# A change to a kernel

A Trainium2 kernel in raw Bass. Each change is traced through the code before it is run; then its result is given, and at the end why.

## The inputs

The reference program's inputs, by name, type and shape:

~~~text
L0_attn_x: float32 [8, 256, 128]
L0_attn_wq: float32 [1024, 128]
L0_attn_w_kv_down: float32 [64, 128]
L0_attn_w_k_up: float32 [1024, 64]
L0_attn_w_v_up: float32 [1024, 64]
L0_attn_wo: float32 [128, 1024]
L0_ffn_gate_w: float32 [128, 8]
L0_ffn_gate_b: float32 [8]
L0_ffn_w1: float32 [8, 128, 512]
L0_ffn_b1: float32 [8, 512]
L0_ffn_w2: float32 [8, 512, 128]
L0_ffn_b2: float32 [8, 128]
~~~

## The kernel

This version passes the check below. Parts that the changes do not touch are left out, as marked.

~~~python
from contextlib import ExitStack
import numpy as np
import concourse.bass as bass
from concourse import mybir
F32 = mybir.dt.float32
F32R = mybir.dt.float32r
BF16 = mybir.dt.bfloat16
I32 = mybir.dt.int32
U32 = mybir.dt.uint32
ALU = mybir.AluOpType
ACT = mybir.ActivationFunctionType
X_AXIS = mybir.AxisListType.X
P = 128
B, S, C = 8, 256, 128
NT = B * S // P
TPB = S // P
H, HD = 16, 64
HALF = HD // 2
LAT = 64
NG = 4
HPG = H // NG
NP = H // 2
NI = 2 * NG
E, FF = 8, 512
FB = FF // P
TOP_K = 2
NR = NT + E - 2
B1W = E * FF // P
BW = B1W + E * C // P
LN_EPS = 1e-5
NEG = -1e30
SW = P + S
def host_constants():
    f = np.float32
    inv = (f(1.0) / f(10000.0) ** (np.arange(0, HD, 2, dtype=f) / f(HD))).astype(f)
    ang = np.arange(S, dtype=f)[None, :] * np.tile(inv, HPG)[:, None]
# ... lines 37 to 49 left out
def wait(eng, s, v):
    if not isinstance(v, int) or v > 0:
        eng.wait_ge(s, v)
def build(nc, x, wqT, w_down, w_downT, w_kupT, w_vup, woT, gate_w, gate_b, w1, b1, w2, b2,
          c_rot, c_ident, c_mask, c_before, c_expert, c_excl, c_incl, c_tile, out):
    with ExitStack() as ctx:
        def sb(name, shape, dt=F32):
            return ctx.enter_context(nc.sbuf_tensor(name, shape, dt))
        def sem(name):
            return ctx.enter_context(nc.semaphore(name))
        bank = [ctx.enter_context(nc.psum_tensor(f"bank{i}", [P, 512], F32)) for i in range(8)]
        s_bank, t_bank, j_bank, o_bank, y_bank = bank[0:2], bank[2:4], bank[4:6], bank[6], bank[7]
        sorted_x = nc.dram_tensor("sorted_x", [NR * P, C], F32).ap()
        sorted_g = nc.dram_tensor("sorted_g", [NR * P, C], F32).ap()
        ident = sb("ident", [P, P])
        mask = sb("mask", [P, SW])
        x_sb = sb("x_sb", [P, NT, C])
        xn = sb("xn", [P, NT, C])
        gate = xn
        xnT_h = sb("xnT_h", [P, NT * P], F32R)
        xnT_l = sb("xnT_l", [P, NT * P], F32R)
        rot = sb("rot", [P, 2, 2 * S])
# ... lines 72 to 76 left out
        lat_all = sb("lat_all", [P, 2, NT, LAT], F32R)
# ... lines 78 to 83 left out
        b2_sb = sb("b2_sb", [3, E * C], BF16)
        rot_out = sb("rot_out", [P, 2, 2, 2 * S])
        staged = sb("staged", [P, 2, 2, 2, S])
        qk_sb = sb("qk_sb", [P, 2, NP, S])
        masked = sb("masked", [P, 2, SW])
        negmax = sb("negmax", [P, 2, 2])
        rowsum = sb("rowsum", [P, 2, 2])
        rden = sb("rden", [P, 2, 2])
        pexp = sb("pexp", [P, 2, SW])
        probs = sb("probs", [P, 2, SW])
        probsT = sb("probsT", [P, 2, 2, SW], F32R)
        lat = sb("lat", [P, 2, 2, 3 * LAT], F32R)
        ctxT = sb("ctxT", [P, NP, S])
        y_keep = sb("y_keep", [P, 4, C])
        gated = sb("gated", [P, 2, C])
        res = sb("res", [P, 2, C])
        def start_tensors():
            with ExitStack() as ph:
                t = {}
                for name, shape, dt in (
                        ("wq_in", [P, H * HD], F32), ("wdn", [LAT, C], F32), ("wdnT", [C, LAT], F32),
                        ("wdnT_h", [C, LAT], F32R), ("wdnT_l", [C, LAT], F32R),
                        ("wkup", [LAT, H * HD], F32), ("wv_sb", [P, NP, LAT], F32), ("wo_sb", [P, NP, C], F32),
                        ("gw", [C, E], F32), ("gw_h", [C, E], F32R), ("gw_l", [C, E], F32R), ("gb", [P, E], F32),
                        ("cex", [P, NT, E], F32), ("cexcl", [P, E, E], F32), ("cincl", [P, E, E], F32),
                        ("ctile", [1, NR, E], F32), ("cbef", [P, P], F32), ("cbef16", [P, P], BF16),
                        ("halfneg", [P, NT], F32), ("zeros", [P, C], F32),
                        ("st6", [P, NT, 6], F32), ("mv", [P, NT, 2], F32), ("veps", [P, NT], F32),
                        ("rstd", [P, NT], F32), ("lg", [P, NT, E], F32), ("top", [P, NT, E], F32),
                        ("topi", [P, NT, E], U32), ("topf", [P, NT, 2], F32), ("estar", [P, NT], F32),
                        ("hot", [P, NT, E], F32), ("hot16", [P, NT, E], BF16), ("cnt_i", [P, E], I32),
                        ("tiles_i", [P, E], I32), ("tiles_f", [P, E], F32), ("prod", [P, 2, E, E], F32),
                        ("excl", [P, E], F32), ("incl", [P, E], F32), ("base", [P, E], F32),
                        ("rank", [P, NT, E], F32), ("rank2", [P, NT, E], F32), ("posf", [P, NT], F32),
                        ("cmp", [1, NR, E], F32), ("tef", [1, NR], F32),
                        ("bias_in", [P, BW], F32), ("bias_rest", [P, 2, BW], F32), ("bias_parts", [P, 3, BW], BF16)):
                    t[name] = ph.enter_context(nc.sbuf_tensor(name, shape, dt))
                return t
        T = start_tensors()
# ... lines 123 to 163 left out
        proj_done = sem("proj_done")
        rope_done = sem("rope_done")
        staged_ready = sem("staged_ready")
# ... lines 167 to 170 left out
        rden_ready = sem("rden_ready")
        probs_ready = sem("probs_ready")
# ... lines 173 to 175 left out
        pv_done = sem("pv_done")
        ctx_ready = sem("ctx_ready")
        lat_ready = sem("lat_ready")
        y_done = sem("y_done")
        y_read = sem("y_read")
        res_ready = sem("res_ready")
        out_done = sem("out_done")
# ... lines 183 to 191 left out
        e_done = sem("e_done")
        z_ready = sem("z_ready")
        g_ready = sem("g_ready")
        g_out = sem("g_out")
        g_in = sem("g_in")
        NC_IN = 7
        rows = (slice(0, P), slice(P, SW))
        def program(eng, start, body, experts):
            start()
            body(0, False)
            experts()
            body(1, False)
            with eng.Fori(2, B - 1) as b:
                body(b, False)
            body(B - 1, True)
        def over_tile_pairs(eng, pair):
            pair(0)
            with eng.Fori(1, NR // 2) as m:
                pair(2 * m)
        def early(b):
            return isinstance(b, int) and b < 2
        block = ctx.enter_context(nc.Block())
        @block.sync
        def _(sp):
            def place(b, g):
                sp.wait_ge(staged_ready, NI * b + 2 * g + 2)
                sp.sem_inc(store_turn, 1)
                wait(sp, scores_done, H * b + HPG * (g + 1) - H)
                for hh in range(HPG):
                    for half in range(2):
                        to = HD * (hh % 2) + HALF * half
                        sp.dma_start(qk_sb[to:to + HALF, :, 2 * g + hh // 2, :],
                                     staged[HALF * hh:HALF * (hh + 1), g % 2, half]).then_inc(qk_in[g], 16)
            def start():
                sp.sem_inc(out_done, 16)
                xv = x.rearrange("b (n p) c -> p (b n) c", p=P)
                def rows_in(q):
                    n = slice(q * NT // 4, (q + 1) * NT // 4)
                    sp.dma_start(x_sb[:, n, :], xv[:, n, :]).then_inc(x_in[q], 16)
                rows_in(0)
                sp.dma_start(T["wdn"][:], w_down).then_inc(wk_in, 16)
                sp.dma_start(T["wkup"][:], w_kupT).then_inc(wk_in, 16)
                sp.dma_start(T["wq_in"][:], wqT).then_inc(wq_in, 16)
                sp.dma_start(ident[:], c_ident).then_inc(id_in, 16)
                sp.dma_start(rot[:], c_rot).then_inc(m_in, 16)
                for q in range(1, 4):
                    rows_in(q)
# ... lines 239 to 257 left out
                for i in range(3):
                    sp.dma_start(b1_sb[i:i + 1, :].rearrange("a (p f) -> a p f", f=B1W),
                                 T["bias_parts"][:, i, 0:B1W]).then_inc(fb_spread, 16)
                    sp.dma_start(b2_sb[i:i + 1, :].rearrange("a (p f) -> a p f", p=P),
                                 T["bias_parts"][:, i, B1W:BW]).then_inc(fb_spread, 16)
            def store(b):
                ov = out.rearrange("b (n p) c -> b p n c", p=P)[bass.ds(b, 1)].rearrange("a p n c -> (a p) n c")
                sp.dma_start(ov, res[:]).then_inc(out_done, 16)
            def body(b, last):
                if not last:
                    for g in range(NG):
                        place(b + 1, g)
                if not early(b):
                    sp.wait_ge(res_ready, b - 1)
                    sp.sem_inc(store_turn, 1)
                    store(b)
                if last:
                    for k in range(2):
                        sp.wait_ge(res_ready, B - 1 + k)
                        store(k)
            def experts():
                sp.wait_ge(scattered, 16 * NT)
                def pair(j):
                    for i in range(2):
                        wait(sp, xsT_done, j + i - 1)
                        sp.dma_start(xs[:, i, :], sorted_x[bass.ds((j + i) * P, P), :]).then_inc(xs_in[i], 16)
                over_tile_pairs(sp, pair)
                for q in range(2):
                    n = slice(q * NR // 2, (q + 1) * NR // 2)
                    sp.wait_ge(g_ready, q + 1)
                    sp.dma_start(sorted_g.rearrange("(j p) c -> p j c", p=P)[:, n, :], z[:, n, :]).then_inc(g_out, 16)
            program(sp, start, body, experts)
            sp.wait_ge(out_done, 16 * B + 16)
        @block.gpsimd
        def _(pool):
            def rotated(b, n):
                pool.wait_ge(rope_done, NI * b + n + 1)
                g = n // 2
                if g >= 2:
                    pool.wait_ge(qk_in[g - 2], 128 * b + 128)
                else:
                    wait(pool, qk_in[g + 2], 128 * b)
                pool.tensor_tensor(staged[:, g % 2, :, n % 2, :], rot_out[:, n % 2, :, 0:S], rot_out[:, n % 2, :, S:2 * S],
                                   op=ALU.add).then_inc(staged_ready, 1)
            def scale(b, h):
                pool.wait_ge(rden_ready, H * b + h + 1)
                wait(pool, probsT_done, H * b + h - 1)
                pool.sem_inc(scale_turn, 1)
                for i, c in enumerate(rows):
                    m = pool.tensor_scalar(probs[:, h % 2, c], pexp[:, h % 2, c], rden[:, h % 2, i:i + 1], 1.0,
                                           ALU.mult, ALU.mult)
                m.then_inc(probs_ready, 1)
            def scatter(n):
                if n == 0:
                    pool.wait_ge(zero_out, 16)
                    pool.wait_ge(pos_ready, 1)
                pool.indirect_dma_start(
                    out=sorted_x, out_offset=bass.IndirectOffsetOnAxis(ap=pos[:, n:n + 1], axis=0),
                    in_=xn[:, n, :], in_offset=None).then_inc(scattered, 16)
            def gather(n):
                if n == 0:
                    pool.wait_ge(scattered, 16 * NT)
                    pool.wait_ge(g_out, 32)
                pool.indirect_dma_start(
                    out=gate[:, n, :], out_offset=None, in_=sorted_g,
                    in_offset=bass.IndirectOffsetOnAxis(ap=pos[:, n:n + 1], axis=0)).then_inc(g_in, 16)
            def start():
                pool.memset(T["zeros"][:], 0.0).then_inc(zero_ready, 1)
                pool.memset(mask[:, P:2 * P], 0.0)
                pool.memset(lat[:].bitcast(F32), 0.0)
                pool.memset(T["halfneg"][:], -0.5).then_inc(zero_ready, 1)
                pool.wait_ge(zero_ready, 2)
                for q in range(4):
                    n = slice(q * NT // 4, (q + 1) * NT // 4)
                    pool.wait_ge(var_ready, q + 1)
                    pool.tensor_tensor(T["rstd"][:, n], T["veps"][:, n], T["halfneg"][:, n],
                                       op=ALU.pow).then_inc(rstd_ready, 1)
                    if q < 2:
                        for n in (2 * q, 2 * q + 1):
                            rotated(0, n)
                for n in range(4, NI):
                    rotated(0, n)
            def body(b, last):
                for h in range(H):
                    if not early(b):
                        if h + 1 < H:
                            scale(b, h + 1)
                        elif not last:
                            scale(b + 1, 0)
                    elif h == H - 1 and b == 1:
                        scale(2, 0)
                    if h % 2 == 0 and h > 0 and not last:
                        rotated(b + 1, h // 2 - 1)
                    if early(b) and h >= 4:
                        for n in ((2 * h - 8, 2 * h - 7) if h < 8 else (h,)):
                            (scatter, gather)[b](n)
                if not last:
                    rotated(b + 1, NI - 1)
            program(pool, start, body, lambda: None)
        @block.vector
        def _(dve):
            step = [0]
            def then(ins):
                step[0] += 1
                ins.then_inc(dve_step, 1)
                dve.wait_ge(dve_step, step[0])
            def rotate(b, n):
                dve.wait_ge(proj_done, NI * b + n + 1)
                wait(dve, staged_ready, NI * b + n - 1)
                for r in range(2):
                    m = dve.tensor_tensor(rot_out[:, n % 2, r, :], j_bank[n % 2][:], rot[:, r, :], op=ALU.mult)
                m.then_inc(rope_done, 1)
            def row_max(b, h):
                for i, c in enumerate(rows):
                    t = dve.tensor_tensor_reduce(masked[:, h % 2, c], s_bank[h % 2][:, c], mask[:, c], -1.0, -NEG * 1e8,
                                                 ALU.add, ALU.min, negmax[:, h % 2, i:i + 1])
                t.then_inc(masked_ready, 1)
            def denominators(b, h, ahead=True):
                dve.wait_ge(exp_done, H * b + h + 1)
                if ahead:
                    dve.wait_ge(scores_done, H * b + h + 3)
                dve.reciprocal(rden[:, h % 2, :], rowsum[:, h % 2, :]).then_inc(rden_ready, 1)
            def scale(b, h):
                dve.wait_ge(rden_ready, H * b + h + 1)
                wait(dve, probsT_done, H * b + h - 1)
                for i, c in enumerate(rows):
                    m = dve.tensor_scalar(probs[:, h % 2, c], pexp[:, h % 2, c], rden[:, h % 2, i:i + 1], None, ALU.mult)
                m.then_inc(probs_ready, 1)
            def probs_low(b, h):
                dve.wait_ge(probsT_high, H * b + h + 1)
                dve.tensor_tensor(probsT[:, h % 2, 1, :], t_bank[h % 2][:, 0:SW], probsT[:, h % 2, 0, :].bitcast(F32),
                                  op=ALU.subtract).then_inc(probsT_ready, 1)
            def stats(q):
                dve.wait_ge(x_in[q], 16)
                n4 = range(q * NT // 4, (q + 1) * NT // 4)
                for n in n4:
                    last = dve.bn_stats(T["st6"][:, n, :], x_sb[:, n, :])
                then(last)
                for n in n4:
                    last = dve.bn_aggr(T["mv"][:, n, :], T["st6"][:, n, :])
                then(last)
                n = slice(q * NT // 4, (q + 1) * NT // 4)
                dve.tensor_scalar(T["veps"][:, n], T["mv"][:, n, 1], LN_EPS, None, ALU.add).then_inc(var_ready, 1)
            def normalise(q):
                dve.wait_ge(rstd_ready, q + 1)
                for n in range(q * NT // 4, (q + 1) * NT // 4):
                    dve.tensor_scalar(xn[:, n, :], x_sb[:, n, :], T["mv"][:, n, 0:1], T["rstd"][:, n:n + 1],
                                      ALU.subtract, ALU.mult).then_inc(xn_ready, 1)
            def turned_low(q):
                dve.wait_ge(xT_high, q + 1)
                c = slice(q * 512, (q + 1) * 512)
                dve.tensor_tensor(xnT_l[:, c], bank[q][:], xnT_h[:, c].bitcast(F32), op=ALU.subtract).then_inc(xT_low, 1)
# ... lines 410 to 427 left out
            def route_place():
# ... lines 429 to 446 left out
                then(dve.tensor_reduce(T["tef"][:], T["cmp"][:], X_AXIS, ALU.add))
                dve.tensor_scalar(tile_e[:], T["tef"][:], float(E - 1), None, ALU.min).then_inc(tile_ready, 1)
            def split_biases():
                parts, rest = T["bias_parts"], T["bias_rest"]
# ... lines 451 to 456 left out
            def start():
                def weight_low(n, lo, hi, whole, k):
                    dve.wait_ge(wsplit_high, n + 1)
                    dve.scalar_tensor_tensor(out=lo, in0=whole, scalar=k, in1=hi.bitcast(F32), op0=ALU.mult,
                                             op1=ALU.subtract).then_inc(wsplit_low, 1)
                dve.memset(ones16[:], 1.0).then_inc(hot_ready, 1)
                stats(0)
                normalise(0)
                weight_low(0, wq_l[:], wq_h[:], T["wq_in"][:], HD ** -0.5)
                for q in range(2):
                    dve.wait_ge(wk_high, q + 1)
                    c = slice(q * 512, (q + 1) * 512)
                    dve.tensor_tensor(wk_l[:, c], bank[4 + q][:], wk_h[:, c].bitcast(F32),
                                      op=ALU.subtract).then_inc(wk_low, 1)
                turned_low(0)
                dve.wait_ge(m_in, 48)
                for n in range(2):
                    rotate(0, n)
                for q in range(1, 4):
                    stats(q)
                    normalise(q)
                    for n in (2 * q, 2 * q + 1):
                        rotate(0, n)
                    turned_low(q)
                weight_low(1, T["wdnT_l"][:], T["wdnT_h"][:], T["wdnT"][:], 1.0)
                weight_low(2, T["gw_l"][:], T["gw_h"][:], T["gw"][:], 1.0)
                for q in range(2):
                    dve.wait_ge(lat_high, q + 1)
                    n = slice(q * NT // 2, (q + 1) * NT // 2)
                    dve.tensor_tensor(lat_all[:, 1, n, :], bank[2 + q][:].rearrange("p (n l) -> p n l", l=LAT),
                                      lat_all[:, 0, n, :].bitcast(F32), op=ALU.subtract).then_inc(lat_low, 1)
                dve.wait_ge(zero_ready, 2)
                for h in range(3):
                    dve.wait_ge(scores_done, h + 1)
                    if h == 2:
                        dve.wait_ge(exp_done, 1)
                    row_max(0, h)
                dve.wait_ge(c_in, 16 * NC_IN)
                dve.tensor_copy(T["cbef16"][:], T["cbef"][:]).then_inc(hot_ready, 1)
                denominators(0, 0, ahead=False)
                scale(0, 0)
            def body(b, last):
                for h in range(H):
                    if h + 1 < H:
                        denominators(b, h + 1, ahead=(h + 3 < H or not last))
                    elif not last:
                        denominators(b + 1, 0)
                    if h + 3 < H:
                        row_max(b, h + 3)
                    elif not last:
                        row_max(b + 1, h + 3 - H)
                    if early(b) and (h + 1 < H or b == 0):
                        scale(b + (h + 1) // H, (h + 1) % H)
                    if h == 0:
                        wait(dve, pv_done, H * b)
                        dve.tensor_copy(lat[:, :, :, LAT:2 * LAT],
                                        lat_all[:, :, bass.ds(2 * b, 2), :].bitcast(F32)).then_inc(lat_ready, 1)
                    probs_low(b, h)
                    if h % 2 == 0 and h > 0 and not last:
                        rotate(b + 1, h // 2 - 1)
                    if isinstance(b, int) and b == 0 and h < 4:
                        (route_top, route_index, split_biases, route_place)[h]()
                if not last:
                    rotate(b + 1, NI - 1)
                dve.wait_ge(y_done, b + 1)
                if early(b):
                    dve.tensor_copy(y_keep[:, 2 * b:2 * b + 2, :].rearrange("p n c -> p (n c)"),
                                    y_bank[:, 0:2 * C]).then_inc(y_read, 1)
                else:
                    dve.wait_ge(g_in, 16 * NT)
                    dve.wait_ge(out_done, 16 * b - 16)
                    dve.tensor_tensor(gated[:].rearrange("p n c -> p (n c)"), y_bank[:, 0:2 * C],
                                      gate[:, bass.ds(2 * b, 2), :].rearrange("p n c -> p (n c)"),
                                      op=ALU.mult).then_inc(y_read, 1)
                    dve.wait_ge(y_read, b + 1)
                    dve.tensor_tensor(res[:], gated[:], x_sb[:, bass.ds(2 * b, 2), :], op=ALU.add).then_inc(res_ready, 1)
                if last:
                    for k in range(2):
                        dve.tensor_tensor(y_keep[:, 2 * k:2 * k + 2, :], y_keep[:, 2 * k:2 * k + 2, :],
                                          gate[:, 2 * k:2 * k + 2, :], op=ALU.mult).then_inc(y_read, 1)
                        dve.wait_ge(y_read, B + k + 1)
                        dve.wait_ge(out_done, 16 * (B - 1 + k))
                        dve.tensor_tensor(res[:], y_keep[:, 2 * k:2 * k + 2, :], x_sb[:, 2 * k:2 * k + 2, :],
                                          op=ALU.add).then_inc(res_ready, 1)
            def experts():
                def pair(j):
                    dve.wait_ge(xsT_done, j + 2)
                    wait(dve, h_done, j)
                    dve.tensor_copy(xsT[:].rearrange("p i n -> p (i n)"), bank[0][:, 0:2 * P]).then_inc(xsT_ready, 2)
                    for i in range(2):
                        dve.wait_ge(hidT_done, j + i + 1)
                        wait(dve, e_done, j + i - 1)
                        dve.tensor_copy(hidT[:, i].rearrange("p k n -> p (k n)"), t_bank[i][:]).then_inc(hidT_ready, 1)
                    for i in range(2):
                        dve.wait_ge(e_done, j + i + 1)
                        dve.tensor_scalar(z[:, bass.ds(j + i, 1), :].rearrange("p a c -> p (a c)"), bank[6 + i][:, 0:C],
                                          float(TOP_K), None, ALU.mult).then_inc(z_ready, 1)
                over_tile_pairs(dve, pair)
            program(dve, start, body, experts)
        @block.scalar
        def _(act):
            def exponentials(b, h):
                act.wait_ge(masked_ready, H * b + h + 1)
                wait(act, probs_ready, H * b + h - 1)
                for i, c in enumerate(rows):
                    e = act.activation(pexp[:, h % 2, c], masked[:, h % 2, c], ACT.Exp, bias=negmax[:, h % 2, i:i + 1],
                                       scale=-1.0, accum_out=rowsum[:, h % 2, i:i + 1])
                e.then_inc(exp_done, 1)
            def probs_high(b, h):
                act.wait_ge(probsT_done, H * b + h + 1)
                wait(act, pv_done, H * b + h - 1)
                act.copy(probsT[:, h % 2, 0, :], t_bank[h % 2][:, 0:SW]).then_inc(probsT_high, 1)
            def ctx_out(b, p):
                act.wait_ge(pv_done, H * b + 2 * p + 2)
                if p == 0:
                    wait(act, y_done, b)
                act.copy(ctxT[:, p, :], o_bank[:, 0:S]).then_inc(ctx_ready, 1)
            def start():
                act.wait_ge(wq_in, 16)
                act.mul(wq_h[:], T["wq_in"][:], HD ** -0.5).then_inc(wsplit_high, 1)
                act.wait_ge(wk_done, 1)
                for q in range(2):
                    act.copy(wk_h[:, q * 512:(q + 1) * 512], bank[4 + q][:]).then_inc(wk_high, 1)
                for q in range(4):
                    act.wait_ge(xT_done, q + 1)
                    act.copy(xnT_h[:, q * 512:(q + 1) * 512], bank[q][:]).then_inc(xT_high, 1)
                act.wait_ge(w_in, 48)
                act.copy(T["wdnT_h"][:], T["wdnT"][:]).then_inc(wsplit_high, 1)
                act.wait_ge(c_in, 16 * NC_IN)
                act.copy(T["gw_h"][:], T["gw"][:]).then_inc(wsplit_high, 1)
                act.wait_ge(vo_done, 1)
                for q in range(2):
                    act.copy(vo_sb[:, 4 * q:4 * q + 4, :].rearrange("p n c -> p (n c)"), bank[6 + q][:]).then_inc(vo_ready, 1)
                for q in range(2):
                    act.wait_ge(lat_done, q + 1)
                    n = slice(q * NT // 2, (q + 1) * NT // 2)
                    act.copy(lat_all[:, 0, n, :], bank[2 + q][:].rearrange("p (n l) -> p n l", l=LAT)).then_inc(lat_high, 1)
                for h in range(2):
                    exponentials(0, h)
            def body(b, last):
                for h in range(H):
                    if h + 2 < H:
                        exponentials(b, h + 2)
                    elif not last:
                        exponentials(b + 1, h + 2 - H)
                    probs_high(b, h)
                    if h % 2 == 0 and h > 0:
                        ctx_out(b, h // 2 - 1)
                ctx_out(b, NP - 1)
            def experts():
                def pair(j):
                    for i in range(2):
                        act.wait_ge(h_done, j + i + 1)
                        wait(act, hidT_done, j + i - 1)
                        act.activation(hid[:, i, :], j_bank[i][:], ACT.Gelu).then_inc(hid_ready, 1)
                over_tile_pairs(act, pair)
                for q in range(2):
                    n = slice(q * NR // 2, (q + 1) * NR // 2)
                    act.wait_ge(z_ready, (q + 1) * NR // 2)
                    act.activation(z[:, n, :], z[:, n, :], ACT.Silu).then_inc(g_ready, 1)
            program(act, start, body, experts)
        @block.tensor
        def _(pe):
            def split_matmul(o, lhs, rhs, start=True, stop=True):
                (lh, ll), (rh, rl) = lhs, rhs
                pe.matmul(o, lh, rh, start=start, stop=False)
                pe.matmul(o, lh, rl, start=False, stop=False)
                return pe.matmul(o, ll, rh, start=False, stop=stop)
            def project(b, n):
                g, w = n // 2, ((wq_h, wq_l), (wk_h, wk_l))[n % 2]
                wait(pe, rope_done, NI * b + n - 1)
                for half in range(2):
                    c = slice((2 * g + half) * P, (2 * g + half + 1) * P)
                    m = split_matmul(j_bank[n % 2][:, half * S:(half + 1) * S], [v[:, c] for v in w],
                                     [v[:, bass.ds(b * S, S)] for v in (xnT_h, xnT_l)])
                m.then_inc(proj_done, 1)
            def scores(b, h):
                r, p = slice(HD * (h % 2), HD * (h % 2) + HD), h // 2
                if h % HPG == 0:
                    pe.wait_ge(qk_in[h // HPG], 128 * b + 128)
                wait(pe, masked_ready, H * b + h - 1)
                pe.matmul(s_bank[h % 2][:, 0:P], qk_sb[r, 0, p, 0:P], qk_sb[r, 1, p, 0:P], start=True, stop=True)
                pe.matmul(s_bank[h % 2][:, P:SW], qk_sb[r, 0, p, P:S], qk_sb[r, 1, p, :],
                          start=True, stop=True).then_inc(scores_done, 1)
            def turn(b, h):
                pe.wait_ge(probs_ready, H * b + h + 1)
                wait(pe, probsT_ready, H * b + h - 1)
                for k in range(3):
                    t = pe.transpose(t_bank[h % 2][:, k * P:(k + 1) * P], probs[:, h % 2, k * P:(k + 1) * P], ident[:])
                t.then_inc(probsT_done, 1)
            def values(b, h):
                if h == 0:
                    pe.wait_ge(lat_ready, b + 1)
                if h % 2 == 0:
                    wait(pe, ctx_ready, NP * b + h // 2)
                pe.wait_ge(probsT_ready, H * b + h + 1)
                c = slice(LAT, 3 * LAT) if h % 2 == 0 else slice(0, 2 * LAT)
                split_matmul(o_bank[:, 0:S], [lat[:, k, 0, c] for k in range(2)],
                             [probsT[:, h % 2, k, 0:S] for k in range(2)], start=(h % 2 == 0), stop=False)
                split_matmul(o_bank[:, P:S], [lat[:, k, 1, c] for k in range(2)],
                             [probsT[:, h % 2, k, S:SW] for k in range(2)], start=False,
                             stop=(h % 2 == 1)).then_inc(pv_done, 1)
            def output(b, p):
                if p == 0:
                    wait(pe, y_read, b)
                pe.wait_ge(ctx_ready, NP * b + p + 1)
                for i in range(2):
                    m = pe.matmul(y_bank[:, i * C:(i + 1) * C], ctxT[:, p, i * P:(i + 1) * P], vo_sb[:, p, :],
                                  start=(p == 0 and i == 0), stop=(p == NP - 1), skip_group_check=True)
                if p == NP - 1:
                    m.then_inc(y_done, 1)
# ... lines 668 to 672 left out
            def count_tokens():
                hot16 = T["hot16"]
                pe.wait_ge(hot_ready, 3)
                pe.matmul(y_bank[:, 0:NT * E], T["cbef16"][:], hot16[:].rearrange("p n e -> p (n e)"),
                          start=True, stop=False, skip_group_check=True)
                for n in range(NT - 1):
                    pe.matmul(y_bank[:, (n + 1) * E:NT * E].rearrange("p (n e) -> p n e", e=E), ones16[:],
                              hot16[:, n:n + 1, :].broadcast_to([P, NT - 1 - n, E]),
                              start=False, stop=(n == NT - 2), skip_group_check=True)
                for n in range(NT):
                    m = pe.matmul(y_bank[:, 256:256 + E], ones16[:], hot16[:, n, :], start=False, stop=(n == NT - 1),
                                  skip_group_check=True)
                m.then_inc(cnt_done, 1)
# ... lines 686 to 721 left out
            def body(b, last):
                for h in range(H):
                    if h + 3 < H:
                        scores(b, h + 3)
                    elif not last:
                        scores(b + 1, h + 3 - H)
                    if isinstance(b, int) and b == 0 and h == 0:
                        pe.wait_ge(lat_low, 2)
                    turn(b, h)
                    if h > 0:
                        values(b, h - 1)
                    first = isinstance(b, int) and b == 0
                    if first and h == 2:
                        count_tokens()
                    if first and h == 7:
                        pe.wait_ge(pos_ready, 1)
                        for p in range(3):
                            output(b, p)
                    elif h % 2 and h >= (9 if first else 3):
                        output(b, h // 2 - 1)
                    if h % 2 and not last and h < H - 1:
                        project(b + 1, h // 2)
                values(b, H - 1)
                if not last:
                    project(b + 1, NI - 1)
                output(b, NP - 1)
            def experts():
                pe.wait_ge(fb_spread, 96)
                pe.wait_ge(f_in, 16 * (1 + FB))
                pe.wait_ge(tile_ready, 1)
                pe.wait_ge(masked_ready, H + 3)
                pe.wait_ge(rope_done, 2 * NI)
                pe.wait_ge(y_read, 1)
                def pair(j):
                    e = [pe.value_load(tile_e[0:1, bass.ds(j + i, 1)], min_val=0, max_val=E - 1) for i in range(2)]
                    for i in range(2):
                        wait(pe, xs_in[i], j * 8 + 16)
                        wait(pe, xsT_ready, j)
                        pe.transpose(bank[0][:, i * P:(i + 1) * P], xs[:, i, :], ident[:]).then_inc(xsT_done, 1)
                    for i in range(2):
                        pe.wait_ge(xsT_ready, j + 2)
                        wait(pe, hid_ready, j + i - 1)
                        pe.matmul(j_bank[i][:], ones16[0:3, :], b1_sb[:, bass.ds(e[i] * FF, FF)], start=True, stop=False)
                        pe.matmul(j_bank[i][:], xsT[:, i, :], w1_sb[:, bass.ds(e[i] * FF, FF)],
                                  start=False, stop=True).then_inc(h_done, 1)
                    for i in range(2):
                        pe.wait_ge(hid_ready, j + i + 1)
                        wait(pe, hidT_ready, j + i - 1)
                        for k in range(FB):
                            t = pe.transpose(t_bank[i][:, k * P:(k + 1) * P], hid[:, i, k * P:(k + 1) * P], ident[:])
                        t.then_inc(hidT_done, 1)
                    for i in range(2):
                        pe.wait_ge(hidT_ready, j + i + 1)
                        wait(pe, z_ready, j + i - 1)
                        pe.matmul(bank[6 + i][:, 0:C], ones16[0:3, :], b2_sb[:, bass.ds(e[i] * C, C)], start=True, stop=False)
                        for k in range(FB):
                            m = pe.matmul(bank[6 + i][:, 0:C], hidT[:, i, k, :],
                                          w2_sb[:, k, :, :].rearrange("p e c -> p (e c)")[:, bass.ds(e[i] * C, C)],
                                          start=False, stop=(k == FB - 1))
                        m.then_inc(e_done, 1)
                over_tile_pairs(pe, pair)
                pe.wait_ge(z_ready, NR)
            program(pe, start, body, experts)
def kernel(**inputs):
    import concourse.bacc as bacc
    from concourse.bass_utils import run_bass_kernel_spmd
    g = {k: np.asarray(v) for k, v in inputs.items()}
    by_half = lambda w: w.reshape(NG, HPG, 2, HALF, -1).transpose(4, 0, 2, 1, 3).reshape(w.shape[1], H * HD)
    arrays = {
        "x": g["L0_attn_x"],
        "wqT": by_half(g["L0_attn_wq"]),
        "w_down": g["L0_attn_w_kv_down"],
        "w_downT": g["L0_attn_w_kv_down"].T,
        "w_kupT": by_half(g["L0_attn_w_k_up"]),
        "w_vup": g["L0_attn_w_v_up"].reshape(NP, 2 * HD, LAT).transpose(1, 0, 2),
        "woT": g["L0_attn_wo"].reshape(C, NP, 2 * HD).transpose(2, 1, 0),
        "gate_w": g["L0_ffn_gate_w"],
        "gate_b": g["L0_ffn_gate_b"],
        "w1": g["L0_ffn_w1"],
        "b1": g["L0_ffn_b1"],
        "w2": g["L0_ffn_w2"],
        "b2": g["L0_ffn_b2"],
        **host_constants(),
    }
    arrays = {k: np.ascontiguousarray(v) for k, v in arrays.items()}
    nc = bacc.Bacc("TRN2", target_bir_lowering=False, num_devices=1)
    aps = {k: nc.dram_tensor(f"in_{k}", v.shape, mybir.dt.from_np(v.dtype), kind="ExternalInput").ap()
           for k, v in arrays.items()}
    out = nc.dram_tensor("out", (B, S, C), F32, kind="ExternalOutput").ap()
    build(nc, **aps, out=out)
    r = run_bass_kernel_spmd(nc, [{f"in_{k}": v for k, v in arrays.items()}], core_ids=[0])
    return r.results[0]["out"]
~~~

## The check

Each version is built for the chip and then run in the instruction-level simulator with its race detector on. The run must end, and the outputs must be finite and agree with the reference within bounds. A version can fail by a data race, a semaphore race, a deadlock, NaN or inf, wrong values, a read of memory that it has not written, or a refusal by the build. The simulator fills memory that was never written with NaN and refuses most reads of bytes that still belong to an earlier tile.

## Change 1, to the kernel above

~~~diff
--- before.py
+++ after.py
@@ -87,14 +87,14 @@
         qk_sb = sb("qk_sb", [P, 2, NP, S])
         masked = sb("masked", [P, 2, SW])
         negmax = sb("negmax", [P, 2, 2])
-        rowsum = sb("rowsum", [P, 2, 2])
-        rden = sb("rden", [P, 2, 2])
-        pexp = sb("pexp", [P, 2, SW])
+        rowsum = sb("rowsum", [P, 4, 2])
+        rden = sb("rden", [P, 4, 2])
+        pexp = sb("pexp", [P, 4, SW])
         probs = sb("probs", [P, 2, SW])
         probsT = sb("probsT", [P, 2, 2, SW], F32R)
         lat = sb("lat", [P, 2, 2, 3 * LAT], F32R)
         ctxT = sb("ctxT", [P, NP, S])
-        y_keep = sb("y_keep", [P, 4, C])
+        y_keep = sb("y_keep", [P, 2, C])
         gated = sb("gated", [P, 2, C])
         res = sb("res", [P, 2, C])
         def start_tensors():
@@ -195,21 +195,28 @@
         g_out = sem("g_out")
         g_in = sem("g_in")
         NC_IN = 7
+        POOL_HEADS = 5
         rows = (slice(0, P), slice(P, SW))
-        def program(eng, start, body, experts):
+        def program(eng, start, body, finish, experts):
             start()
             body(0, False)
+            finish(0)
             experts()
             body(1, False)
             with eng.Fori(2, B - 1) as b:
                 body(b, False)
             body(B - 1, True)
+            finish(B - 1)
         def over_tile_pairs(eng, pair):
             pair(0)
             with eng.Fori(1, NR // 2) as m:
                 pair(2 * m)
-        def early(b):
-            return isinstance(b, int) and b < 2
+        def at(b, *which):
+            return isinstance(b, int) and b in which
+        def after(b, h):
+            return (b, h + 1) if h + 1 < H else (b + 1, 0)
+        def by_pool(b, h):
+            return not at(b, 0, 1) or (b == 0 and h < POOL_HEADS)
         block = ctx.enter_context(nc.Block())
         @block.sync
         def _(sp):
@@ -264,17 +271,22 @@
                 ov = out.rearrange("b (n p) c -> b p n c", p=P)[bass.ds(b, 1)].rearrange("a p n c -> (a p) n c")
                 sp.dma_start(ov, res[:]).then_inc(out_done, 16)
             def body(b, last):
-                if not last:
-                    for g in range(NG):
-                        place(b + 1, g)
-                if not early(b):
+                if not at(b, 0):
+                    place(b, NG - 1)
+                if not at(b, 0, 1):
                     sp.wait_ge(res_ready, b - 1)
                     sp.sem_inc(store_turn, 1)
+                    store(b - 1)
+                if not last:
+                    for g in range(NG - 1):
+                        place(b + 1, g)
+                else:
+                    sp.wait_ge(res_ready, B - 1)
+                    store(0)
+            def finish(b):
+                if b == B - 1:
+                    sp.wait_ge(res_ready, B)
                     store(b)
-                if last:
-                    for k in range(2):
-                        sp.wait_ge(res_ready, B - 1 + k)
-                        store(k)
             def experts():
                 sp.wait_ge(scattered, 16 * NT)
                 def pair(j):
@@ -286,7 +298,7 @@
                     n = slice(q * NR // 2, (q + 1) * NR // 2)
                     sp.wait_ge(g_ready, q + 1)
                     sp.dma_start(sorted_g.rearrange("(j p) c -> p j c", p=P)[:, n, :], z[:, n, :]).then_inc(g_out, 16)
-            program(sp, start, body, experts)
+            program(sp, start, body, finish, experts)
             sp.wait_ge(out_done, 16 * B + 16)
         @block.gpsimd
         def _(pool):
@@ -304,7 +316,7 @@
                 wait(pool, probsT_done, H * b + h - 1)
                 pool.sem_inc(scale_turn, 1)
                 for i, c in enumerate(rows):
-                    m = pool.tensor_scalar(probs[:, h % 2, c], pexp[:, h % 2, c], rden[:, h % 2, i:i + 1], 1.0,
+                    m = pool.tensor_scalar(probs[:, h % 2, c], pexp[:, h % 4, c], rden[:, h % 4, i:i + 1], 1.0,
                                            ALU.mult, ALU.mult)
                 m.then_inc(probs_ready, 1)
             def scatter(n):
@@ -337,23 +349,19 @@
                             rotated(0, n)
                 for n in range(4, NI):
                     rotated(0, n)
+                scale(0, 0)
             def body(b, last):
                 for h in range(H):
-                    if not early(b):
-                        if h + 1 < H:
-                            scale(b, h + 1)
-                        elif not last:
-                            scale(b + 1, 0)
-                    elif h == H - 1 and b == 1:
-                        scale(2, 0)
-                    if h % 2 == 0 and h > 0 and not last:
-                        rotated(b + 1, h // 2 - 1)
-                    if early(b) and h >= 4:
+                    if not (last and h == H - 1) and by_pool(*after(b, h)):
+                        scale(*after(b, h))
+                    if h == 1 and not at(b, 0):
+                        rotated(b, NI - 1)
+                    if h % 2 and h > 1 and not last:
+                        rotated(b + 1, (h - 3) // 2)
+                    if at(b, 0, 1) and h >= 4:
                         for n in ((2 * h - 8, 2 * h - 7) if h < 8 else (h,)):
                             (scatter, gather)[b](n)
-                if not last:
-                    rotated(b + 1, NI - 1)
-            program(pool, start, body, lambda: None)
+            program(pool, start, body, lambda b: None, lambda: None)
         @block.vector
         def _(dve):
             step = [0]
@@ -361,12 +369,13 @@
                 step[0] += 1
                 ins.then_inc(dve_step, 1)
                 dve.wait_ge(dve_step, step[0])
-            def rotate(b, n):
-                dve.wait_ge(proj_done, NI * b + n + 1)
-                wait(dve, staged_ready, NI * b + n - 1)
-                for r in range(2):
-                    m = dve.tensor_tensor(rot_out[:, n % 2, r, :], j_bank[n % 2][:], rot[:, r, :], op=ALU.mult)
-                m.then_inc(rope_done, 1)
+            def rotate(b, n, r):
+                if r == 0:
+                    dve.wait_ge(proj_done, NI * b + n + 1)
+                    wait(dve, staged_ready, NI * b + n - 1)
+                m = dve.tensor_tensor(rot_out[:, n % 2, r, :], j_bank[n % 2][:], rot[:, r, :], op=ALU.mult)
+                if r == 1:
+                    m.then_inc(rope_done, 1)
             def row_max(b, h):
                 for i, c in enumerate(rows):
                     t = dve.tensor_tensor_reduce(masked[:, h % 2, c], s_bank[h % 2][:, c], mask[:, c], -1.0, -NEG * 1e8,
@@ -376,12 +385,14 @@
                 dve.wait_ge(exp_done, H * b + h + 1)
                 if ahead:
                     dve.wait_ge(scores_done, H * b + h + 3)
-                dve.reciprocal(rden[:, h % 2, :], rowsum[:, h % 2, :]).then_inc(rden_ready, 1)
+                dve.reciprocal(rden[:, h % 4, :], rowsum[:, h % 4, :]).then_inc(rden_ready, 1)
             def scale(b, h):
+                if at(b, 0) and h == POOL_HEADS:
+                    dve.wait_ge(probs_ready, h)
                 dve.wait_ge(rden_ready, H * b + h + 1)
                 wait(dve, probsT_done, H * b + h - 1)
                 for i, c in enumerate(rows):
-                    m = dve.tensor_scalar(probs[:, h % 2, c], pexp[:, h % 2, c], rden[:, h % 2, i:i + 1], None, ALU.mult)
+                    m = dve.tensor_scalar(probs[:, h % 2, c], pexp[:, h % 4, c], rden[:, h % 4, i:i + 1], None, ALU.mult)
                 m.then_inc(probs_ready, 1)
             def probs_low(b, h):
                 dve.wait_ge(probsT_high, H * b + h + 1)
@@ -471,12 +482,14 @@
                 turned_low(0)
                 dve.wait_ge(m_in, 48)
                 for n in range(2):
-                    rotate(0, n)
+                    for r in range(2):
+                        rotate(0, n, r)
                 for q in range(1, 4):
                     stats(q)
                     normalise(q)
                     for n in (2 * q, 2 * q + 1):
-                        rotate(0, n)
+                        for r in range(2):
+                            rotate(0, n, r)
                     turned_low(q)
                 weight_low(1, T["wdnT_l"][:], T["wdnT_h"][:], T["wdnT"][:], 1.0)
                 weight_low(2, T["gw_l"][:], T["gw_h"][:], T["gw"][:], 1.0)
@@ -494,50 +507,59 @@
                 dve.wait_ge(c_in, 16 * NC_IN)
                 dve.tensor_copy(T["cbef16"][:], T["cbef"][:]).then_inc(hot_ready, 1)
                 denominators(0, 0, ahead=False)
-                scale(0, 0)
+            def latents(b):
+                wait(dve, pv_done, H * b)
+                dve.tensor_copy(lat[:, :, :, LAT:2 * LAT],
+                                lat_all[:, :, bass.ds(2 * b, 2), :].bitcast(F32)).then_inc(lat_ready, 1)
+            def gate_product(b):
+                dve.wait_ge(y_done, b + 1)
+                dve.wait_ge(g_in, 16 * NT)
+                dve.wait_ge(out_done, 16 * b)
+                dve.tensor_tensor(gated[:].rearrange("p n c -> p (n c)"), y_bank[:, 0:2 * C],
+                                  gate[:, bass.ds(2 * b, 2), :].rearrange("p n c -> p (n c)"),
+                                  op=ALU.mult).then_inc(y_read, 1)
+            def residual(b):
+                dve.wait_ge(y_read, b + 1)
+                dve.tensor_tensor(res[:], gated[:], x_sb[:, bass.ds(2 * b, 2), :], op=ALU.add).then_inc(res_ready, 1)
             def body(b, last):
                 for h in range(H):
-                    if h + 1 < H:
-                        denominators(b, h + 1, ahead=(h + 3 < H or not last))
-                    elif not last:
-                        denominators(b + 1, 0)
+                    if not (last and h == H - 1):
+                        denominators(*after(b, h), ahead=(h + 3 < H or not last))
                     if h + 3 < H:
                         row_max(b, h + 3)
                     elif not last:
                         row_max(b + 1, h + 3 - H)
-                    if early(b) and (h + 1 < H or b == 0):
-                        scale(b + (h + 1) // H, (h + 1) % H)
+                    if not last and not by_pool(*after(b, h)):
+                        scale(*after(b, h))
+                    probs_low(b, h)
                     if h == 0:
-                        wait(dve, pv_done, H * b)
-                        dve.tensor_copy(lat[:, :, :, LAT:2 * LAT],
-                                        lat_all[:, :, bass.ds(2 * b, 2), :].bitcast(F32)).then_inc(lat_ready, 1)
-                    probs_low(b, h)
-                    if h % 2 == 0 and h > 0 and not last:
-                        rotate(b + 1, h // 2 - 1)
-                    if isinstance(b, int) and b == 0 and h < 4:
+                        latents(b)
+                        if not at(b, 0, 1):
+                            rotate(b, NI - 1, 1)
+                    elif not last:
+                        if h % 2:
+                            rotate(b + 1, h // 2, 0)
+                        else:
+                            rotate(b + 1, h // 2 - 1, 1)
+                    if h == 2 and not at(b, 0, 1):
+                        gate_product(b - 1)
+                    if h == 3 and not at(b, 0, 1):
+                        residual(b - 1)
+                    if at(b, 0) and h < 4:
                         (route_top, route_index, split_biases, route_place)[h]()
-                if not last:
-                    rotate(b + 1, NI - 1)
-                dve.wait_ge(y_done, b + 1)
-                if early(b):
-                    dve.tensor_copy(y_keep[:, 2 * b:2 * b + 2, :].rearrange("p n c -> p (n c)"),
-                                    y_bank[:, 0:2 * C]).then_inc(y_read, 1)
+                    if last and h == 8:
+                        dve.wait_ge(out_done, 16 * (B - 1))
+                        then(dve.tensor_tensor(y_keep[:], y_keep[:], gate[:, 0:2, :], op=ALU.mult))
+                        dve.tensor_tensor(res[:], y_keep[:], x_sb[:, 0:2, :], op=ALU.add).then_inc(res_ready, 1)
+            def finish(b):
+                if b == 0:
+                    rotate(1, NI - 1, 1)
+                    dve.wait_ge(y_done, 1)
+                    dve.tensor_copy(y_keep[:].rearrange("p n c -> p (n c)"), y_bank[:, 0:2 * C]).then_inc(y_read, 1)
                 else:
-                    dve.wait_ge(g_in, 16 * NT)
-                    dve.wait_ge(out_done, 16 * b - 16)
-                    dve.tensor_tensor(gated[:].rearrange("p n c -> p (n c)"), y_bank[:, 0:2 * C],
-                                      gate[:, bass.ds(2 * b, 2), :].rearrange("p n c -> p (n c)"),
-                                      op=ALU.mult).then_inc(y_read, 1)
-                    dve.wait_ge(y_read, b + 1)
-                    dve.tensor_tensor(res[:], gated[:], x_sb[:, bass.ds(2 * b, 2), :], op=ALU.add).then_inc(res_ready, 1)
-                if last:
-                    for k in range(2):
-                        dve.tensor_tensor(y_keep[:, 2 * k:2 * k + 2, :], y_keep[:, 2 * k:2 * k + 2, :],
-                                          gate[:, 2 * k:2 * k + 2, :], op=ALU.mult).then_inc(y_read, 1)
-                        dve.wait_ge(y_read, B + k + 1)
-                        dve.wait_ge(out_done, 16 * (B - 1 + k))
-                        dve.tensor_tensor(res[:], y_keep[:, 2 * k:2 * k + 2, :], x_sb[:, 2 * k:2 * k + 2, :],
-                                          op=ALU.add).then_inc(res_ready, 1)
+                    dve.wait_ge(out_done, 16 * B)
+                    gate_product(b)
+                    residual(b)
             def experts():
                 def pair(j):
                     dve.wait_ge(xsT_done, j + 2)
@@ -552,15 +574,15 @@
                         dve.tensor_scalar(z[:, bass.ds(j + i, 1), :].rearrange("p a c -> p (a c)"), bank[6 + i][:, 0:C],
                                           float(TOP_K), None, ALU.mult).then_inc(z_ready, 1)
                 over_tile_pairs(dve, pair)
-            program(dve, start, body, experts)
+            program(dve, start, body, finish, experts)
         @block.scalar
         def _(act):
             def exponentials(b, h):
                 act.wait_ge(masked_ready, H * b + h + 1)
-                wait(act, probs_ready, H * b + h - 1)
+                wait(act, probs_ready, H * b + h - 3)
                 for i, c in enumerate(rows):
-                    e = act.activation(pexp[:, h % 2, c], masked[:, h % 2, c], ACT.Exp, bias=negmax[:, h % 2, i:i + 1],
-                                       scale=-1.0, accum_out=rowsum[:, h % 2, i:i + 1])
+                    e = act.activation(pexp[:, h % 4, c], masked[:, h % 2, c], ACT.Exp, bias=negmax[:, h % 2, i:i + 1],
+                                       scale=-1.0, accum_out=rowsum[:, h % 4, i:i + 1])
                 e.then_inc(exp_done, 1)
             def probs_high(b, h):
                 act.wait_ge(probsT_done, H * b + h + 1)
@@ -600,8 +622,11 @@
                     elif not last:
                         exponentials(b + 1, h + 2 - H)
                     probs_high(b, h)
+                    if h == 0 and not at(b, 0, 1):
+                        ctx_out(b - 1, NP - 1)
                     if h % 2 == 0 and h > 0:
                         ctx_out(b, h // 2 - 1)
+            def finish(b):
                 ctx_out(b, NP - 1)
             def experts():
                 def pair(j):
@@ -614,7 +639,7 @@
                     n = slice(q * NR // 2, (q + 1) * NR // 2)
                     act.wait_ge(z_ready, (q + 1) * NR // 2)
                     act.activation(z[:, n, :], z[:, n, :], ACT.Silu).then_inc(g_ready, 1)
-            program(act, start, body, experts)
+            program(act, start, body, finish, experts)
         @block.tensor
         def _(pe):
             def split_matmul(o, lhs, rhs, start=True, stop=True):
@@ -725,25 +750,27 @@
                         scores(b, h + 3)
                     elif not last:
                         scores(b + 1, h + 3 - H)
-                    if isinstance(b, int) and b == 0 and h == 0:
+                    if at(b, 0) and h == 0:
                         pe.wait_ge(lat_low, 2)
                     turn(b, h)
                     if h > 0:
                         values(b, h - 1)
-                    first = isinstance(b, int) and b == 0
-                    if first and h == 2:
+                    elif not at(b, 0, 1):
+                        values(b - 1, H - 1)
+                    if at(b, 0) and h == 2:
                         count_tokens()
-                    if first and h == 7:
+                    if at(b, 0) and h == 7:
                         pe.wait_ge(pos_ready, 1)
                         for p in range(3):
                             output(b, p)
-                    elif h % 2 and h >= (9 if first else 3):
+                    elif h == 1 and not at(b, 0, 1):
+                        output(b - 1, NP - 1)
+                    elif h % 2 and h >= (9 if at(b, 0) else 3):
                         output(b, h // 2 - 1)
-                    if h % 2 and not last and h < H - 1:
+                    if h % 2 == 0 and not last:
                         project(b + 1, h // 2)
+            def finish(b):
                 values(b, H - 1)
-                if not last:
-                    project(b + 1, NI - 1)
                 output(b, NP - 1)
             def experts():
                 pe.wait_ge(fb_spread, 96)
@@ -781,7 +808,7 @@
                         m.then_inc(e_done, 1)
                 over_tile_pairs(pe, pair)
                 pe.wait_ge(z_ready, NR)
-            program(pe, start, body, experts)
+            program(pe, start, body, finish, experts)
 def kernel(**inputs):
     import concourse.bacc as bacc
     from concourse.bass_utils import run_bass_kernel_spmd
~~~

### Trace

1. The diff in order.
- Buffers: `rowsum`, `rden`, `pexp` go from 2 to 4 slots; `y_keep` shrinks to `[P, 2, C]`.
- `program` gains `finish`, called after body 0 and after body B-1. New `at`, `after`, `by_pool`, `POOL_HEADS = 5`.
- sync: `place(b, 3)` moves to the next body; `store(b - 1)` replaces `store(b)`; the last body stores batch 0, and finish stores batch 7.
- gpsimd: `scale` reads slot `h % 4`; `scale(0, 0)` in start; Pool scales heads 0..4 of batch 0; `rotated` shifts later.
- vector: `rotate` split by r; `latents` after `probs_low`; gate product and residual move to the next body's h = 2, 3; batch 0's residual at h == 8 of the last; new `finish`.
- scalar: `exponentials` waits `h - 3`; last `ctx_out` moves to the next body.
- tensor: last `values` and `output` move on; `project` at even h.

2. Space. `pexp` grows 2*384*4 = 3072 bytes, `rowsum` and `rden` 16 each; `y_keep` gives back 1024. Net +2080 bytes per partition. Left-out allocations keep the total from being formed.

3. What happens to batch 1 in the new schedule? `finish` runs only for 0 and B-1. In body(1) the last steps are `values(1, 14)` and output(1, 6). The deferred `values(b - 1, H - 1)` is guarded by `not at(b, 0, 1)`, so b = 2 runs values(1, 15). Body 1 skips it because finish(0) did values(0, 15). Scalar: finish(0) does ctx_out(0, 7), b = 2 does ctx_out(1, 7). Vector: gate_product(1) at b = 2, h = 2. Batch 0 is kept in `y_keep`. Counts agree: pv_done is 16 per batch.

4. Pool/Vector division of scales. Batch 0: Pool 0..4, Vector 5..15 plus batch 1's 0..15. In Vector body 0, h = 15, `after` gives (1, 0), `by_pool(1, 0)` is `not at(1,0,1)` = False or b == 0 False: Vector scales. Body 1, h = 15: (2, 0), by Pool; Vector skips. In a Fori b, `b + 1` is not an int, so `at` is False and Pool scales. Body 6 to 7 likewise; body 7 is the int 7. Each head once.
`probs_ready` is incremented by two engines. Vector head 5 waits `probs_ready, 5`, so Pool's first five precede. Pool's scale(2, 0) waits `rden_ready` 33, issued by Vector in body 1 at h = 15 after scale(1, 15) was issued at h = 14. Is scale(1,15)'s completion ordered before Pool's increment? Pool also waits `probsT_done` 31, meaning turn(1, 14), not 15. The semaphore increments of one strict FIFO engine: scale(1,15) precedes the reciprocal on Vector, and VectorE's queue is strict FIFO with the next op not starting until the pipe empties, unless not held. The prior code had `scale(2, 0)` behind the same wait. For (2, 0) `denominators` waits `scores_done` 32+3. PE issues scores(2, 2) at body 1, h = 15, after turn(1, 14). Completion of the increment of scale(1,15) before that of a later Vector instruction on the same queue holds in order. Closed by the reciprocal's `rden_ready` increment.

5. Does Pool's early scale cause a cycle in batch 0? Pool start: scale(0,0) waits rden_ready 1, from Vector's start end. Vector's start needs `rstd_ready` 4, staged_ready for rotate(0, n) up to 6, and `scores_done` 3; all come before scale(0,0) on Pool. Scores need qk_in, sync place(0, g) in start, in left-out lines. rotated(0, 7) was already in start. Open to that point only.
Body 0 Pool: scale(0, 1) waits rden 2 and probsT_done max 0. h = 1: scale(0,2), rden 3, probsT_done 1. h = 3: scale(0,4), rotated(1, 0). h = 4..: rotated or scatter. Scatter(0) waits `pos_ready`, from Vector route_place at h = 3. Vector h = 3 first: denominators(0,4), needs exp_done 5 and scores_done 7; row_max(0, 6); probs_low(0, 3), needs probsT_high 4, needs turn(0,3), probs 3 by Pool at its h = 2, not blocked. rotate(1, 1, 0) waits proj_done 8+2 and staged_ready 8; project(1,1) at PE h = 2. Fine. Vector h = 4: scale(0,5) waits probs_ready 5: Pool h = 3 scale(0,4), before rotated(1,0) and the scatter. OK.

6. Rotation chain. Vector rotate(b+1, n, 0) at h = 2n+1, r = 1 at h = 2n+2. Both read `j_bank[n % 2]`. `rot_out` is reused after `staged_ready, NI*b+n-1`: for n=2 that needs 1 rotated. Pool's rotated(b+1, n) is at h = 2n+3, following rope_done at h = 2n+2. n = 6 at Pool h = 15; n = 7 at next h = 1. Vector n = 7, r = 0 at h = 15, r = 1 at next h = 0 (b ≥ 2), or finish(0) → rotate(1, 7, 1). For body 1: `if not at(b, 0, 1)` skips it, finish(0) did it. For body 1 to 2: rotate(2, 7, 0) at body 1, h = 15; b = 2, h = 0: r = 1. Good. Last body: `rotate(7, 7, 1)` at h = 0, `elif not last` skips the rest. Good.
Between r = 0 and r = 1, does something overwrite j_bank? project(b, n+2) waits `rope_done, NI*b + n + 1`, completing r = 1 of n. Good. PE project at h = 2n; project(b+1, 2) at h = 4 waits rope_done 8(b+1)+1, Vector h = 2. Fine. project(b+1, 0) at h = 0 waits rope_done 8(b+1)-1, i.e. n = 6 of batch b, done earlier. project(b+1,1) at h = 2 waits n = 7 of b, Vector h = 0. Fine.

7. Placement chain. sync `place(b, 3)` waits staged_ready 8b+8, by Pool body b, h = 1. It waits `scores_done, H*b + 16 - 16` = 16b: previous batch's group 3 read. Then scores(b, 12) at PE h = 9. Body b, sync: place(b,3), then `wait_ge(res_ready, b - 1)` and store(b-1), then place(b+1, 0..2). res_ready b-1 at b = 2 is 1: residual(1). Vector does residual(b-1) at h = 3. place(b+1, 0) waits staged 8(b+1)+2, Pool h = 5. OK.
Pool rotated(b+1, 0), g = 0, waits qk_in[2] at 128(b+1): place(b, 2), made in body b-1. rotated(b+1, 2), g = 1 at h = 7, waits qk_in[3] 128(b+1): place(b,3). Good. rotated(b, 7), g = 3, waits qk_in[1] 128b+128: place(b, 1). place(b, 1) waits scores_done 16b+8-16, i.e. fine. rotated(b+1, 4) at h = 11 waits qk_in[0]: place(b+1, 0), which waits scores_done 16(b+1)+4-16 = 16b+4, done. rotated(b+1,6) at h = 15 waits qk_in[1] of place(b+1,1), scores 16b+8: done at h = 4.
scores(b+1, 0) at PE h = 13 waits qk_in[0]: Pool rotated(b+1,1) at h = 5. Good. scores(b,8) at h = 5 waits qk_in[2] placed in body b-1 after rotated(b,5) at h = 13. scores(b, 12) needs place(b,3).
For batch 1: place(1, 3) in sync body 1, since body 0 places only 0..2. Pool body 0 rotated(1, 0..6) at h 3..15, body 1, h = 1: rotated(1, 7). Needs finish(0) rotate on Vector. Sync runs experts() between, waiting `scattered`. Pool scatter in body 0: all 16 at h ≥ 4. No wait by Pool body 0 on place(1,3)? rotated(1, 2) waits qk_in[3] 128, batch 0's. Good. But gather in body 1 at h = 4 waits `g_out` 32, and the experts need only Vector, PE, Activation. Good.

8. Do the experts collide with batch 1's carried state? PE experts write `bank[0]`, `j_bank`, `t_bank`, banks 6 and 7. Carry: scores(1, 0..2) in s_bank. PE waits `masked_ready, H + 3`, rope_done 16: Vector finish(0)'s rotate(1,7,1), before Vector experts. Project(1,7) is at h = 14. y_read 1 is finish(0). `o_bank` is bank 6: PE's `finish` values(0,15), ctx_out(0,7), then output(0,7) waits ctx_ready 8; y_read 1 follows y_done. Closed. t_bank: turn(0, 15) read by probs_low before values(0,15)'s probsT_ready. Good. rope_done 16 covers j_bank.

9. Four-slot statistics: exp slot `h % 4`, wait `probs_ready, H*b + h - 3` means head h-4 was scaled. Head h-4's scale read pexp and rden slot. rowsum slot: read by the reciprocal of h-4, earlier than rden_ready, so covered. Reciprocal writing rden slot h%4: waits exp_done h+1, which implied probs_ready h-3. Good. `masked` is 2-slot: row_max(b, h) writes `masked[h % 2]` and `negmax`, read by exp of h-2. What orders that? row_max(b, h+3) runs after denominators(b, h+1), waiting exp_done h+2, i.e. exp of head h+1. Covered. `probs` slots: scale(h) waits probsT_done h-1, turn of h-2. Good.
In start, row_max(0,2) waits exp_done 1. Activation exponentials(0, 0..1) unchanged.
Previously the wait `scores_done ... h+3` in denominators guards the s_bank? row_max(b,h+3) writes no bank but reads scores(h+3), after denominators(h+1) waited scores_done h+1+3 = h+4. OK. PE order: scores(h+3) waits masked h+2, row_max(h+1). Fine; the final two have ahead False.

10. `latents(b)` after `probs_low(b, 0)`. It waits pv_done 16b. PE: body b, h = 0: scores(b,3), turn(b,0), values(b-1, 15). values(b-1,15) waits probsT_ready 16b; done by probs_low(b-1,15). Then values(b, 0) at h = 1 waits lat_ready b+1. Does turn(b,0) need latents? No. probs_low(b,0) waits turn(b,0), probs_high waits pv_done 16b-1: values(b-1,14) at h = 15. Good. Activation order: exponentials(b,2), probs_high(b,0), ctx_out(b-1,7) waiting pv_done 16b. ctx_out(b,0) at h = 2 waits `y_done, b`: PE output(b-1, 7) at h = 1, after values(b,0), which waits ctx_ready 8b (ctx_out(b-1,7)). Fine. Its ctxT slot 7 is not overwritten. probs_high(b,1) waits pv_done 16b, fine. probs_low has no wait on the previous slot's read except probs_high's.

11. y_bank: output(b, 0) at PE h = 3 waits y_read b. For b = 2: y_read 2 = gate_product(1) at Vector h = 2 of b = 2. Vector before it: denominators(b,3) needs scores_done b,5 → at PE h = 2; row_max(b,5) reads scores(b,5), PE h = 2; probs_low(b,2) needs turn 2; rotate(b+1,0,1). No need of PE h = 3. gate_product waits y_done b (PE h = 1) and `out_done, 16*(b-1)`.
Out_done starts at 16; stores 1.. add 16. gate_product(k) waits 16k; at k = 1: 16, fulfilled by sem_inc. k = 2: 32: store(1). It guards `res` before residual(k). k = 6 in body 7: 96, stores 1..5. Residual(6) → res_ready 6. Body 7 sync: wait res_ready 6, store(6) → 112. Vector h = 8: out_done 16*7 = 112. Good. Then res_ready 7; sync: `res_ready, B - 1` = 7, store(0) → 128. finish: Vector waits 128, gate_product(7) also waits 112, residual res_ready 8; sync waits 8, store(7), then 144 = 16*8+16. Good.
y_read: finish(0) 1, then k+1; residual(7) waits 8: y_read is 8. Good. body 7, PE output(7,0) waits y_read 7: gate_product(6) → 7. Good.
WAR on `gated`: gate_product(k) versus residual(k-1) read: same engine, and out_done 16k follows the store after residual(k-1). Good.
Write `y_keep` in place: `y_keep[:]` as both output and in0, same elements. It was written by finish(0), and the same-engine read lies far behind with y_read 1. Does Vector itself wait on it? Residual(1)'s `y_read, 2` does. `then` waits dve_step with its counter step[0]; all then calls are outside Fori, in order, and the body-7 call continues the count. Good.

12. `g_in`, 16*NT gathers, Pool body 1, precede gate_product(1). For body 7's `gate[:, 0:2]`, Vector has waited g_in in gate_product. `gate` aliases `xn`, whose scatter reads are finished by `scattered` 256.

13. store_turn and scale_turn. Sync increments store_turn in place and before store. scale_turn on Pool now first counts scale(0,0). Who waits on them? No printed line does; the weight-loading queue may sit in the omitted lines, or the incs only order Sync's engine. Counts of scale_turn before were Pool scales from b = 2; a wait may not be seen. The printed changes touch no such wait.
Is the sem_inc perhaps a lone barrier marker? In sync, last body's store(0) and finish store lack it, as the old k-loop did.

14. Pool's scale while Vector runs, batch 0: Pool scale(0,0) reads rden after rden_ready. Pool on `probs` in slots 0,1; Vector's scale(0,5) slot 1 waits probsT_done 4, turn(0,3) done. Pool's scale(0,4) on slot 0. Disjoint. Semaphore race on probs_ready: a wait by exponentials (0,h) at values ≤5 is met only by Pool's; later ones only after 5. For Activation b = 2, h = 3: probs_ready 32 is scale(1,15); Pool's scale(2,0) comes after it. Ordering there rests on Pool's observing rden_ready 33 after scale(1,15), issued in the same Vector queue; probs_low(1,14) between them too. At (1,15)→(2,0), Vector: scale(1,15) at h = 14, probs_low(1,14), rotate, then h = 15 denominators(2,0). Before, the handover looked the same in shape. In the old code did exp's waits pin it, and now does exp_done 33 imply probs_ready 30 only? Exponentials(2,0) waits 32-3 = 29. The old wait was 31, also short of 32. So the handover never rested on that wait. In-order completion on Vector closes it.

15. PSUM conflict: y_bank (bank 7) read at Vector h = 2 against PE output(b,0), held by y_read. o_bank: values(b, 0) waits ctx_ready 8b; values(b,2) waits ctx_ready 8b+1. output(b, h//2-1) at h = 3 waits ctx_ready 8b+1, present from Activation h = 2. For h = 7, batch 0: output(0,0..2); count_tokens' y_bank counts are read before pos_ready. Then h = 9: output(0, 3), up to h = 15: 6, finish: 7. For b = 1: h = 1 does `elif h == 1 and not at(...)` False, then h ≥ 3. Good.

16. Forecast: the lagged tail balances, with every batch's head 15, projection 7 and store made once. The riskiest new access is Vector's delayed read of y_bank in gate_product(b - 1), closed by `wait(pe, y_read, b)` at output(b, 0); the next is Pool's early scale of batch 0, closed by `dve.wait_ge(probs_ready, h)`. Residual doubt lies in the total SBUF space, the left-out start lines and the probs_ready handover at batch 2. A pass is expected.

Verdict before the run: it passes the check (chance of passing: 80 in 100).

### Result

The version passed the check.

## Why change 1 passed

A near version failed with a data race:

~~~text
RaceCondition: Single-core race (core 0)
WRITE(res) without proper synchronization with prior op READ(res) that updates out_done to 128, but this WRITE only waited on out_done >= 112. The prior op is SDMA packets on HWDGE queue of SP (qSPDynamicHW) engines 0,1,2,3,4,5,6,7,8,9,10,11,12,13,14,15 (#321 on engine 0).
Prior Instruction I-342 :  SP DMACopy wait:S[res_ready]>=7 out=[dt.float32@out_set:[[128, 128], [16384, 2], [1, 128]]] in=[dt.float32@res_set:[[256, 128], [128, 2], [1, 128]]] queue=qSPDynamicHW mode=Copy oob_is_err=True cce_op=AluOpType.bypass single_packet=False ant_dge_precooked=True  update:S[out_done]+=16
[cut]
~~~

From that version to this one:

~~~diff
--- before.py
+++ after.py
@@ -558,4 +558,5 @@
                     dve.tensor_copy(y_keep[:].rearrange("p n c -> p (n c)"), y_bank[:, 0:2 * C]).then_inc(y_read, 1)
                 else:
+                    dve.wait_ge(out_done, 16 * B)
                     gate_product(b)
                     residual(b)
~~~

The tightest place is the single `res` buffer at the end. The last body writes batch 0's result to `res` at `h == 8` and raises `res_ready` to 7. Sync then issues `store(0)`, and `finish` reuses `res` for batch 7.

The code gives the count. `out_done` starts at 16, and stores 1 to 6 bring it to 112. `store(0)` makes it 128, and `store(7)` makes it 144, the value of the final wait.

`gate_product(7)` waits only for `16 * b` = 112, which is met before `store(0)` has read `res`. `finish` therefore needs `dve.wait_ge(out_done, 16 * B)`, which is 128, before `residual(b)`.

The near version lacks exactly that line. Its message names the SP DMACopy I-342, which waits for `res_ready` >= 7 and updates `out_done` to 128. That is `store(0)`. The later write of `res` had waited only for 112, and is likely `residual(7)`, since the message does not print it.

The Trainium skill's DMA page gives the rule: data movement counts as finished only at the full completion increment. The added wait cannot hang, because `store(0)` itself waits for `res_ready` 7, which is raised before `finish`, and Sync has passed its waits ahead of that one once `store(6)` has brought `out_done` to 112, for which Vector waits at `h == 8`.

The trace in hindsight. The forecast was right. Step 11 decided it. It counted stores 1 to 6 up to 112, `store(0)` up to 128 and the wait for 128 in `finish`, and it noted that `gate_product(7)` waits only for 112. Step 16 ranked `y_bank` and the early Pool scale as riskier and left this reuse of `res` out.

Step 7 is false in "the experts need only Vector, PE, Activation": Sync loads `xs` and stores `sorted_g`, and its loads wait for Pool's scatters through `scattered`. The absence of a cycle still stands, since those scatters are issued in Pool's body 0.

The pass settles for this check the total space that step 2 could not form, the start lines left open in step 5, and the `probs_ready` handover of steps 4 and 14. It settles neither the start lines nor the handover for a chip (not run).

To carry over. When stores through one shared buffer are reordered or delayed, recount the completion semaphore in the new store order, and check that each rewrite of the buffer waits for the count reached by the store just before it, above all where a helper derives its count from the batch index.
